# A change to a kernel

A Trainium2 kernel in raw Bass for eight cores. Each change is traced through the code before it is run; then its result is given, and at the end why.

## The inputs

From the reference program:

~~~python
kernel_name = 'mk_sandwich_d1_jaxref_2048_ee11a4'
def setup_inputs(seed: int = 0):
    np.random.seed(seed)
    _w = jnp.asarray
    def _L0_attn_setup():
        import jax, jax.numpy as jnp
        import numpy as np
        B, T, C = (4, 4096, 2048)
        def _scan_op(a, bb):
            g_i, v_i = a
            g_j, v_j = bb
            return (g_j * g_i, g_j * v_i + v_j)
        key = jax.random.key(seed)
        k1, k2 = jax.random.split(key)
        x = jax.random.normal(k1, (B, T, C), dtype=jnp.float32)
        W = jax.random.normal(k2, (2 * C, C), dtype=jnp.float32) * (1.0 / np.sqrt(C))
        b = jnp.zeros((2 * C,), dtype=jnp.float32)
        return {'x': x, 'W': W, 'b': b}
    _L0_attn_in = _L0_attn_setup()
    def _L0_ffn_setup():
        import jax, jax.numpy as jnp
        import numpy as np
        B, S, D, H = (8, 4096, 2048, 5120)
        def ternarize_weight(w):
            abs_mean = jnp.maximum(jnp.mean(jnp.abs(w)), 1e-05)
            thr = 0.7 * abs_mean
            one = jnp.ones((), dtype=w.dtype)
            q = jnp.where(w > thr, one, jnp.where(w < -thr, -one, jnp.zeros((), dtype=w.dtype)))
            return w + jax.lax.stop_gradient(q * abs_mean - w)
        key = jax.random.key(seed)
        k1, k2, k3 = jax.random.split(key, 3)
        x = jax.random.normal(k1, (B, S, D), dtype=jnp.float32)
        w_fc = jax.random.normal(k2, (H, D), dtype=jnp.float32) / np.sqrt(D).astype(np.float32)
        w_proj = jax.random.normal(k3, (D, H), dtype=jnp.float32) / np.sqrt(H).astype(np.float32)
        return {'x': x, 'w_fc': w_fc, 'w_proj': w_proj}
    _L0_ffn_in = _L0_ffn_setup()
    _d = {
        "L0_attn_x": _L0_attn_in["x"],
        "L0_attn_W": _L0_attn_in["W"],
        "L0_attn_b": _L0_attn_in["b"],
        "L0_ffn_w_fc": _L0_ffn_in["w_fc"],
        "L0_ffn_w_proj": _L0_ffn_in["w_proj"],
    }
    _x0 = _d["L0_attn_x"]
    _d["L0_attn_x"] = jax.random.normal(jax.random.fold_in(jax.random.key(seed), 1), (16, 2048, 2048), dtype=_x0.dtype)
    del _x0
    return _d
~~~

## The kernel

This version passes the check below. Parts that the changes do not touch are left out, as marked.

~~~python
import contextlib
import numpy as np
import concourse.bass as bass
import concourse.mybir as mybir
from concourse.bass_utils import run_bass_kernel_spmd
F32 = mybir.dt.float32
BF16 = mybir.dt.bfloat16
FP8 = mybir.dt.float8e4
AF = mybir.ActivationFunctionType
ALU = mybir.AluOpType
AX = mybir.AxisListType
T, C, D, H = 4096, 2048, 4096, 5120
SEQ = 2048
EPS = 1e-5
P = 128
KC = C // P
NP = C // P
CHA = 256
NA = T // CHA
TA = CHA // P
CHF = 512
NF = T // CHF
TF = CHF // P
HT = H // P
NCB = C // 512
# ... lines 26 to 32 stand in the diff
        self.sem, self.n, self.todo, self.seen = sem, 0, [], {}
    def wait(self, *marks):
        for m in marks:
            if m is None:
                continue
            sem, v = m
            if self.seen.get(sem.name, 0) >= v:
                continue
            self.seen[sem.name] = v
            self.todo.append(lambda e, sem=sem, v=v: e.wait_ge(sem, v))
    def do(self, f, *marks):
        self.wait(*marks)
        self.n += 1
        sem = self.sem
        self.todo.append(lambda e: f(e).then_inc(sem, 1))
        return (sem, self.n)
    def quiet(self, f, *marks):
        self.wait(*marks)
        self.todo.append(f)
    def dma(self, slot, f, *marks):
        self.wait(*marks)
        slot.n += 16
        sem, n = slot.sem, slot.n
        self.todo.append(lambda e: f(e).then_inc(sem, 16))
        return (sem, n)
# ... lines 58 to 60 left out
class Slot:
    def __init__(self, sem):
        self.sem, self.n = sem, 0
class op:
    @staticmethod
    def activation(*a, **k):
        return lambda e: e.activation(*a, **k)
    @staticmethod
    def bn_aggr(*a, **k):
        return lambda e: e.bn_aggr(*a, **k)
    @staticmethod
    def bn_stats(*a, **k):
        return lambda e: e.bn_stats(*a, **k)
    @staticmethod
    def copy(*a, **k):
        return lambda e: e.copy(*a, **k)
    @staticmethod
    def dma_start(*a, **k):
        return lambda e: e.dma_start(*a, **k)
    @staticmethod
    def matmul(*a, **k):
        return lambda e: e.matmul(*a, **k)
# ... lines 83 to 86 left out
    def scalar_tensor_tensor(*a, **k):
        return lambda e: e.scalar_tensor_tensor(*a, **k)
# ... lines 89 to 95 left out
    def tensor_scalar(*a, **k):
        return lambda e: e.tensor_scalar(*a, **k)
    @staticmethod
    def tensor_tensor(*a, **k):
        return lambda e: e.tensor_tensor(*a, **k)
    @staticmethod
    def tensor_tensor_scan(*a, **k):
        return lambda e: e.tensor_tensor_scan(*a, **k)
    @staticmethod
    def transpose(*a, **k):
        return lambda e: e.transpose(*a, **k)
def build_program():
    nc = bass.Bass("TRN2", target_bir_lowering=False)
    x_d = nc.dram_tensor("x", [T // P, P, C], F32, kind="ExternalInput").ap()
# ... lines 110 to 121 stand in the diff
    slots = lambda n, k: [Slot(sem(f"{n}{i}")) for i in range(k)]
    with est:
        PE, DVE, ACT, POOL, SP = (Line(sem("s_" + n)) for n in ("pe", "dve", "act", "pool", "sp"))
        def sb(stack, n, s, d):
            return stack.enter_context(nc.sbuf_tensor(n, s, d))
        bT = sb(est, "bT_sb", [P, D // P], F32)
        id32 = sb(est, "id32_sb", [P, P], F32)
        ones = sb(est, "ones", [P, P], F32)
        mhalf = sb(est, "mhalf", [P, 1], F32)
        amc = {n: sb(est, n, [P, 1], F32) for n in
               ("am_fc", "thr_fc", "nthr_fc", "am_pj", "thr_pj", "nthr_pj", "amsq_pj", "red")}
        acc = sb(est, "acc", [P, 80], F32)
        st1 = sb(est, "st1", [P, 24], F32)
        st2 = sb(est, "st2", [P, 24], F32)
        st4 = [sb(est, f"st4_{i}", [P, 24], F32) for i in range(2)]
# ... lines 137 to 147 stand in the diff
        bankB = [psB[:, i * 512:(i + 1) * 512] for i in range(4)]
        ra = contextlib.ExitStack()
        wt = sb(ra, "wt", [P, NP, 2, KC * P], BF16)
        xnT = [sb(ra, f"xnT{i}", [P, KC, CHA], BF16) for i in range(2)]
        gt = [sb(ra, f"gt{i}", [P, CHA], F32) for i in range(2)]
        vt = [sb(ra, f"vt{i}", [P, CHA], F32) for i in range(2)]
        NHT = 22
        hTr = sb(ra, "hTr", [P, NHT, CHA], F32)
        ra.close()
# ... lines 157 to 188 stand in the diff
        t_ones = DVE.do(op.memset(mhalf[:, :], -0.5))
        ring = {"A": 0}
        bank_free = {("A", i): None for i in range(4)} | {("B", i): None for i in range(4)}
        wt_read = {}
        x1_mark = {}
        xnT_mark = {k: [] for k in range(NA)}
        xnT_free = [None, None]
        xn1T_mark = {q: [] for q in range(NF)}
        xn1T_free = [None, None]
        free = {"xin": None, "xn": None, "nm1": None, "rs1": None, "rs2": None, "nm2": None,
                "xr": None, "rs4": None, "sc4": None, "bs4": None}
        def ln_stats(src, t_in):
            for j in range(4):
                t = DVE.do(op.bn_stats(st1[:, 6 * j:6 * j + 6], src[:, 512 * j:512 * j + 512]), t_in)
            t = DVE.do(op.bn_aggr(sm["mv1"][:, :], st1[:, :]), t, free["nm1"])
            t = DVE.do(op.tensor_scalar(out=s1["ve1"][:, :], in0=sm["mv1"][:, 1:2], scalar1=EPS,
                                        scalar2=None, op0=ALU.add), t)
            return POOL.do(op.tensor_tensor(out=s1["rs1"][:, :], in0=s1["ve1"][:, :], in1=mhalf[:, :],
                                            op=ALU.pow), t, t_ones, free["rs1"])
        def ln_norm(src, t_rs):
            t = DVE.do(op.scalar_tensor_tensor(
                out=s1["nm1"][:, :], in0=sm["mv1"][:, 0:1], scalar=-1.0, in1=s1["rs1"][:, :],
                op0=ALU.mult, op1=ALU.mult), t_rs, free["rs1"])
            t = ACT.do(op.activation(out=xn[:, :], in_=src[:, :], func=AF.Identity,
                                     bias=s1["nm1"][:, :], scale=s1["rs1"][:, :]), t, free["xn"])
            free["nm1"] = free["rs1"] = t
            return t
        def row_of(n):
            if n < T // P:
# ... lines 218 to 220 left out
            n -= T // P
            q, tt = divmod(n, TF)
            return (x1_d[n], n, xn1T[q % 2][:, :, tt * P:(tt + 1) * P], d_tr[q % 2],
                    lambda: xn1T_free[q % 2], xn1T_mark[q])
        def ln_transpose(n, t):
            _, _, dst, slot, dst_free, marks = row_of(n)
            t = SP.dma(slot, op.dma_start(out=dst, in_=xn[:, :], transpose=True), t, dst_free())
            free["xn"] = t
            marks.append(t)
        def ln_load(n):
            src, row, _, _, _, _ = row_of(n)
            return SP.dma(d_xin, op.dma_start(out=xin[:, :], in_=src), free["xin"],
                          None if row is None else x1_mark[row])
        def rows():
            last = 2 * (T // P)
            t_in = ln_load(TA)
            yield
            for n in range(TA, last):
                t = ln_stats(xin, t_in)
                yield
                t = ln_norm(xin, t)
                free["xin"] = t
                yield
                if n + 1 < last:
                    t_in = ln_load(n + 1)
# ... lines 246 to 252 stand in the diff
        nslab = [0]
        def slab_load(src, n=3):
            i = nslab[0] % n
            nslab[0] += 1
            t = SP.dma(d_w[i], op.dma_start(out=stage[i], in_=src), slab_free[i])
            return i, t
        acc_free = [None]
        phase = [""]
        half = [False]
        def abs_pass(srcs):
            phase[0] = "abs"
            ahead = []
            for n in range(len(srcs)):
                while len(ahead) < min(3, len(srcs) - n):
                    ahead.append(slab_load(srcs[n + len(ahead)]))
                i, t = ahead.pop(0)
                slab_free[i] = ACT.do(op.activation(out=stage[i], in_=stage[i], func=AF.Abs,
                                                    accum_out=acc[:, n:n + 1]), t, acc_free[0])
                yield
        def tern_pass(srcs, thr, nthr, dst, marks, share):
            phase[0] = "tern"
            ahead = []
            def lower(n, i, t):
                k = n % 3
                if share:
                    t = ACT.do(op.activation(out=qst[k][:, :], in_=stage[i], func=AF.Sign, scale=1.0 - 2.0 ** -24,
                                             bias=thr, saturate=False), t, q_free[k])
                return t
            def store(n, t):
                q_free[n % 3] = marks[n] = SP.dma(d_q[n % 3], op.dma_start(out=dst(n), in_=qst[n % 3][:, :]), t)
            low = done = None
            for n in range(len(srcs)):
                if done is not None:
                    store(n - 1, done)
                while len(ahead) < min(3, len(srcs) - n):
                    ahead.append(slab_load(srcs[n + len(ahead)]))
                i, t = ahead.pop(0)
                k = n % 3
                if share and low is not None:
                    t = DVE.do(op.scalar_tensor_tensor(
                        out=qst[k][:, :], in0=stage[i], scalar=thr, in1=qst[k][:, :],
                        op0=ALU.is_gt, op1=ALU.min, saturate=False), low)
                else:
                    t = DVE.do(op.tensor_scalar(
                        out=qst[k][:, :], in0=stage[i], scalar1=nthr, scalar2=-1.0,
                        op0=ALU.is_lt, op1=ALU.mult, saturate=False), t, q_free[k])
                    t = DVE.do(op.scalar_tensor_tensor(
                        out=qst[k][:, :], in0=stage[i], scalar=thr, in1=qst[k][:, :],
                        op0=ALU.is_gt, op1=ALU.add, saturate=False), t)
                slab_free[i] = done = t
                half[0] = True
                yield
                half[0] = False
                if ahead:
                    low = lower(n + 1, *ahead[0])
                yield
            store(len(srcs) - 1, done)
        def mean_abs(n, am, thr, nthr):
            t = DVE.do(op.tensor_reduce(out=amc["red"][:, :], in_=acc[:, 0:n], axis=AX.X, op=ALU.add),
                       (ACT.sem, ACT.n))
            acc_free[0] = t
            yield
            b = ring["A"] % 4
            ring["A"] += 1
            t = PE.do(op.matmul(bankA[b][:, 0:1], ones[:, :], amc["red"][:, :], start=True, stop=True),
                      t, t_ones, bank_free["A", b])
            yield
            t = DVE.do(op.tensor_scalar(out=amc[am][:, :], in0=bankA[b][:, 0:1], scalar1=1.0 / (H * C),
                                        scalar2=EPS, op0=ALU.mult, op1=ALU.max), t)
            bank_free["A", b] = t
            t = DVE.do(op.tensor_scalar(out=amc[thr][:, :], in0=amc[am][:, :], scalar1=0.7,
                                        scalar2=None, op0=ALU.mult), t)
            t = DVE.do(op.tensor_scalar(out=amc[nthr][:, :], in0=amc[thr][:, :], scalar1=-1.0,
                                        scalar2=None, op0=ALU.mult), t)
            DVE.wait(t)
            ACT.wait(t)
        def prep_fc():
            fcs = [wfc_d[ht, k] for ht in range(HT) for k in range(2)]
            yield from abs_pass(fcs)
# ... lines 332 to 346 stand in the diff
        def w_prefetch(n, depth):
            while len(w_ahead) < min(depth, len(w_todo) - n):
                a = w_todo[n + len(w_ahead)]
                w_ahead.append(slab_load(w_d[a[0], a[1], a[2]], NW))
        def w_load():
            for n, (j, r, k) in enumerate(w_todo):
                w_prefetch(n, NW)
                i, t = w_ahead.pop(0)
                dst = wt[:, j, r, k * 1024:(k + 1) * 1024]
                if r == 0:
                    t = DVE.do(op.tensor_copy(out=dst, in_=stage[i]), t)
                else:
                    t = ACT.do(op.copy(out=dst, in_=stage[i]), t)
                slab_free[i] = t
                w_mark[j, r, k] = t
                if k == 1:
                    yield
# ... lines 364 to 366 left out
        def gemm1(k, j):
            b = ring["A"] % 4
            ring["A"] += 1
            PE.wait(bank_free["A", b], *xnT_mark[k])
            for role in range(2):
                if k == 0:
                    PE.wait(w_mark[j, role, 0], w_mark[j, role, 1])
                for ct in range(KC):
                    f = op.matmul(
                        bankA[b][:, role * CHA:(role + 1) * CHA], wt[:, j, role, ct * P:(ct + 1) * P],
                        xnT[k % 2][:, ct, :], start=(ct == 0), stop=(ct == KC - 1))
                    if role == 1 and ct == KC - 1:
                        t = PE.do(f)
                    else:
                        PE.quiet(f)
# ... lines 382 to 385 left out
            t1 = ACT.do(op.activation(out=gt[n][:, :], in_=bankA[b][:, 0:CHA], func=AF.Sigmoid,
                                      bias=bT[:, j:j + 1]), t, t_const, gv_free[n])
            t = ACT.do(op.activation(out=vt[n][:, :], in_=bankA[b][:, CHA:2 * CHA], func=AF.Tanh,
                                     bias=bT[:, NP + j:NP + j + 1]), t)
# ... lines 390 to 404 left out
        def trans(k, tt, pairs):
            for j in pairs:
                i = (k * NP + j) % NHT
                PE.wait(hT_mark[k, j], *(bank_free["B", b] for b in range(4)), t_const)
# ... lines 409 to 413 left out
        def ln2(k):
            for tt in range(TA):
                row = k * TA + tt
                if tt == TA - 1:
                    trans(k, tt, range(NP))
                    yield
                t_x = POOL.dma(d_xr, op.dma_start(out=xr[:, :], in_=x_d[row]), free["xr"],
                               slab_free[3], slab_free[4])
                yield
                t = t_trans[k, tt]
                for j in range(4):
                    tb = DVE.do(op.bn_stats(st2[:, 6 * j:6 * j + 6], psB[:, 512 * j:512 * j + 512]), t)
                t = DVE.do(op.bn_aggr(sm["mv2"][:, :], st2[:, :]), tb)
                t = DVE.do(op.tensor_scalar(out=s1["ve2"][:, :], in0=sm["mv2"][:, 1:2], scalar1=EPS,
                                            scalar2=None, op0=ALU.add), t)
                t = POOL.do(op.tensor_tensor(out=s1["rs2"][:, :], in0=s1["ve2"][:, :], in1=mhalf[:, :],
                                             op=ALU.pow), t, t_ones, free["rs2"])
                yield
                tn = DVE.do(op.scalar_tensor_tensor(
                    out=s1["nm2"][:, :], in0=sm["mv2"][:, 0:1], scalar=-1.0, in1=s1["rs2"][:, :],
                    op0=ALU.mult, op1=ALU.mult), t, free["nm2"])
                t = DVE.do(op.scalar_tensor_tensor(
                    out=xr[:, :], in0=psB[:, :], scalar=s1["rs2"][:, :], in1=xr[:, :],
                    op0=ALU.mult, op1=ALU.add), t_x)
                for b in range(4):
                    bank_free["B", b] = t
                free["rs2"] = t
                yield
                t = ACT.do(op.activation(out=xr[:, :], in_=xr[:, :], func=AF.Identity,
                                         bias=s1["nm2"][:, :]), t)
                free["nm2"] = t
                DVE.wait(tn)
                x1_mark[row] = free["xr"] = POOL.dma(
                    d_st[0], op.dma_start(out=x1_d[row], in_=xr[:, :]), t)
                yield
        wq_mark = {}
        r_free = [None, None]
        hst_free = [None] * NST
        h_mark = {}
        def wq_load(g):
            wq_mark[g] = SP.dma(
                d_wq, op.dma_start(out=wq[:, 4 * g:4 * g + 4, :], in_=qfc_d[4 * g:4 * g + 4].rearrange("a p c -> p a c")),
                wt_read[4 + g], *(qfc_mark[8 * g + m] for m in range(8)))
        def fc(q, ht):
            b = ring["A"] % 4
            ring["A"] += 1
            bank = bankA[b]
            PE.wait(bank_free["A", b], wq_mark[ht // 4], *xn1T_mark[q])
            for ct in range(KC):
                f = op.matmul(bank, wq[:, ht, ct * P:(ct + 1) * P], xn1T[q % 2][:, ct, :],
                              start=(ct == 0), stop=(ct == KC - 1))
                if ct == KC - 1:
                    t = PE.do(f)
                else:
                    PE.quiet(f)
            fc_read[ht] = t
            if ht == HT - 1:
                xn1T_free[q % 2] = t
            r = rbuf[ht % 2]
            t = ACT.do(op.activation(out=r[:, :], in_=bank, func=AF.Relu, scale=amc["am_fc"][:, :]),
                       t, r_free[ht % 2])
            bank_free["A", b] = t
            g, s = divmod(ht, HG)
            i = (q * (HT // HG) + g) % NST
            t = ACT.do(op.activation(out=hst[i][:, :, s, :], in_=r[:, :].rearrange("p (a b) -> p a b", a=TF),
                                     func=AF.Square), t, hst_free[i])
            r_free[ht % 2] = t
            if s == HG - 1:
                hst_free[i] = h_mark[q, g] = POOL.dma(d_hs[i], op.dma_start(
# ... lines 483 to 533 stand in the diff
            m = POOL.do(op.tensor_tensor(out=s1["rs4"][:, :], in0=s1["ve4"][:, :], in1=mhalf[:, :],
                                         op=ALU.pow), m, t_ones, free["rs4"])
            m = DVE.do(op.tensor_scalar(out=s1["sc4"][:, :], in0=s1["rs4"][:, :],
                                        scalar1=amc["am_pj"][:, :], scalar2=None, op0=ALU.mult), m, free["sc4"])
            free["rs4"] = m
# ... lines 539 to 556 stand in the diff
                    return
        def drain(g):
# ... lines 559 to 565 stand in the diff
            while owed[0] >= 1.0:
                owed[0] -= 1.0
                step(g)
        t_a = SP.dma(d_xin, op.dma_start(out=xin[:, :], in_=x_d[0]))
        t_b = SP.dma(d_xb[0], op.dma_start(out=xr[:, :], in_=x_d[1]))
        w_prefetch(0, 3)
        wl = w_load()
        free["xin"] = t_a = ln_norm(xin, ln_stats(xin, t_a))
        ln_transpose(0, t_a)
        slab_free[3] = slab_free[4] = t_b = ln_norm(xr, ln_stats(xr, t_b))
        step(wl, 1)
        ln_transpose(1, t_b)
        step(wl, 1)
# ... lines 579 to 581 left out
        def back_slot(k, j):
            n = {0: 1, 3: 1, 4: 1, 5: 1, 7: 1, 8: 1, 10: 1, 11: 1}.get(j, 0)
# ... lines 584 to 589 left out
        for k in range(NA):
            last = k == NA - 1
            for j in range(NP):
# ... lines 593 to 596 left out
                if last:
                    if j == 2:
                        xn1T_free[0] = wt_read[1]
                    step(ROWS, {2: 2, 3: 1, 4: 2, 6: 1, 7: 1, 8: 2, 10: 1, 11: 1, 12: 2}.get(j, 0))
# ... lines 601 to 604 left out
                elif phase[0] != "tern":
                    if j not in (2, 8):
                        step(PREP)
                elif j in (0, 2, 5, 6, 9, 11, 12, 13, 14, 15):
                    step(PREP)
                if last and 5 <= j < 15:
                    wq_load(j - 5)
                tv = gemm1(k, j)
                if half[0]:
                    step(PREP)
                if k > 0:
                    back_late(j)
                scan(k, j, tv)
# ... lines 618 to 623 stand in the diff
                    back_slot(NA - 1, ht)
                    if ht == NP - 1:
                        a_end = (PE.sem, PE.n), (DVE.sem, DVE.n), (ACT.sem, ACT.n)
                if ht >= 2 and ht % 2 == 0 and ht <= 32:
                    step(ROWS)
                if q < NF - 1:
                    prep_steps(PREP2, 0.64)
# ... lines 631 to 640 stand in the diff
                if q < NF - 1:
# ... lines 642 to 666 stand in the diff
        with nc.Block() as block:
            @block.sync
            def _(e):
                SP.play(e)
            @block.tensor
            def _(e):
                PE.play(e)
            @block.vector
            def _(e):
                DVE.play(e)
            @block.scalar
            def _(e):
                ACT.play(e)
            @block.gpsimd
            def _(e):
                POOL.play(e)
    return nc
def kernel(L0_attn_x, L0_attn_W, L0_attn_b, L0_ffn_w_fc, L0_ffn_w_proj):
    f = lambda a: np.asarray(a, dtype=np.float32)
    x, W, b, wfc, wpj = map(f, (L0_attn_x, L0_attn_W, L0_attn_b, L0_ffn_w_fc, L0_ffn_w_proj))
# ... lines 687 to 693 stand in the diff
    in_maps = []
    for i in range(8):
        xs = c(x[2 * i:2 * i + 2]).reshape(T // P, P, C)
        in_maps.append(dict(x=xs, W=Wl, bT=bT, wfc=wfcl, wpj=wpjl, id32=id32))
    res = run_bass_kernel_spmd(nc, in_maps, core_ids=list(range(8)))
    outs = [np.asarray(r["out"]).reshape(2, SEQ, C) for r in res.results]
    return np.concatenate(outs, axis=0)
~~~

## The check

Each version is built for the chip and then run in the instruction-level simulator with its race detector on. The run must end, and the outputs must be finite and agree with the reference within bounds. A version can fail by a data race, a semaphore race, a deadlock, NaN or inf, wrong values, a read of memory that it has not written, or a refusal by the build. The simulator fills memory that was never written with NaN and refuses most reads of bytes that still belong to an earlier tile. The race detector takes semaphore waits and drains, with what follows from them, as order. Queue order serves between TensorE's matmuls and transposes, except in the row-tile case below; on another engine it does not order a compute instruction's write after an earlier compute instruction's read, whatever the distance. It also counts as data races, when nothing orders them, two engines on one PSUM bank and 32-partition quadrant, reads included; two matmuls from different row tiles of one tiling mode into one bank and quadrant; and two Pool instructions in which different Q7 cores both read or both write the same 16 partitions, the cores being counted from each operand's start partition. A wait on an engine's compute instruction covers its earlier compute instructions. Most reads of SBUF or PSUM bytes last written under another tensor's name are refused, padding included.

## Change 1, to the kernel above

~~~diff
--- before.py
+++ after.py
@@ -26,7 +26,8 @@
 HG = 4
 NW = 5
 NST = 3
-NH = 3
+NPC = 5
+HH = HT // 2
 QDT = FP8
 class Line:
     def __init__(self, sem):
@@ -110,12 +111,12 @@
     w_d = nc.dram_tensor("W", [NP, 2, 2, P, 8 * P], F32, kind="ExternalInput").ap()
     bT_d = nc.dram_tensor("bT", [P, D // P], F32, kind="ExternalInput").ap()
     wfc_d = nc.dram_tensor("wfc", [HT, 2, P, 8 * P], F32, kind="ExternalInput").ap()
-    wpj_d = nc.dram_tensor("wpj", [NCB, HT // 2, P, 2 * 512], F32, kind="ExternalInput").ap()
+    wpj_d = nc.dram_tensor("wpj", [2, HH, 2, P, 2 * 512], F32, kind="ExternalInput").ap()
     id32_d = nc.dram_tensor("id32", [P, P], F32, kind="ExternalInput").ap()
     out_d = nc.dram_tensor("out", [T // P, P, C], F32, kind="ExternalOutput").ap()
     x1_d = nc.dram_tensor("x1_s", [T // P, P, C], F32).ap()
     qfc_d = nc.dram_tensor("qfc_s", [HT, P, KC * P], QDT).ap()
-    qpj_d = nc.dram_tensor("qpj_s", [NCB, P, HT * 512], QDT).ap()
+    w7_d = nc.dram_tensor("w7_s", [7, P, 2, HH, 512], QDT).ap()
     h_d = nc.dram_tensor("h_s", [T // P, P, HT * P], BF16).ap()
     est = contextlib.ExitStack()
     sem = lambda n: est.enter_context(nc.semaphore(n))
@@ -137,11 +138,19 @@
         sm = {n: sb(est, n, [P, 2], F32) for n in ("mv1", "mv2", "mv4")}
         s1 = {n: sb(est, n, [P, 1], F32) for n in
               ("ve1", "rs1", "nm1", "ve2", "rs2", "nm2", "ve4", "rs4", "sc4", "bs4")}
-        xin = sb(est, "xin", [P, C], F32)
-        xn = sb(est, "xn", [P, C], BF16)
-        xr = sb(est, "xr", [P, C], F32)
-        slab = [sb(est, f"slab{i}", [P, 1024], F32) for i in range(3)]
-        qst = [sb(est, f"qst{i}", [P, 1024], QDT) for i in range(3)]
+        cm = contextlib.ExitStack()
+        xin = sb(cm, "xin", [P, C], F32)
+        xn = sb(cm, "xn", [P, C], BF16)
+        slab = [sb(cm, f"slab{i}", [P, 1024], F32) for i in range(3)]
+        xr = sb(cm, "xr", [P, C], F32)
+        qst = [sb(cm, f"qst{i}", [P, 1024], QDT) for i in range(3)]
+        cm.close()
+        cp = contextlib.ExitStack()
+        xb = [sb(cp, f"xb{i}", [P, C // 2], F32) for i in range(2)]
+        y = [sb(cp, f"y{i}", [P, C], F32) for i in range(2)]
+        hs1 = sb(cp, "hs1", [P, HH, P], BF16)
+        cp.close()
+        sb(est, "below", [P, 35 * 1024], FP8)
         psA = [est.enter_context(nc.psum_tensor(f"psA{i}", [P, 512], F32)) for i in range(4)]
         psB = est.enter_context(nc.psum_tensor("psB", [P, 2048], F32))
         bankA = [t[:, :] for t in psA]
@@ -157,32 +166,34 @@
         rf = contextlib.ExitStack()
         xn1T0 = sb(rf, "xn1T0", [P, KC, CHF], BF16)
         rbuf = [sb(rf, f"rbuf{i}", [P, CHF], F32) for i in range(2)]
-        hst = [sb(rf, f"hst{i}", [P, TF, HG, P], BF16) for i in range(NST)]
+        q4 = [sb(rf, f"q4_{i}", [P, 4, 512], QDT) for i in range(2)]
+        q5 = [sb(rf, f"q5_{i}", [P, 5, 512], QDT) for i in range(2)]
+        sb(rf, "gap", [P, 1024], FP8)
         wq = sb(rf, "wq", [P, HT, KC * P], QDT)
         xn1T1 = sb(rf, "xn1T1", [P, KC, CHF], BF16)
-        wpA = sb(rf, "wpA", [P, 2, HT, 512], QDT)
+        hst = [sb(rf, f"hst{i}", [P, TF, HG, P], BF16) for i in range(NST)]
         rf.close()
         xn1T = [xn1T0, xn1T1]
         rp = contextlib.ExitStack()
-        hb0 = sb(rp, "hb0", [P, HT * P], BF16)
-        sb(rp, "gap", [P, 22 * 1024], FP8)
-        wpB = sb(rp, "wpB", [P, 2, HT, 512], QDT)
-        hb = [hb0] + [sb(rp, f"hb{i}", [P, HT * P], BF16) for i in range(1, NH)]
-        y = [sb(rp, f"y{i}", [P, C], F32) for i in range(2)]
-        xq = sb(rp, "xq", [P, C], F32)
+        pc = [sb(rp, f"pc{i}", [P, HH, P], BF16) for i in range(3)]
+        hs0 = sb(rp, "hs0", [P, HH, P], BF16)
+        pc += [sb(rp, f"pc{i}", [P, HH, P], BF16) for i in range(3, NPC)]
+        w7 = {m: sb(rp, f"w7_{m}", [P, 2, HH, 512], QDT) for m in (1, 5, 7, 4, 2, 6, 3)}
         rp.close()
+        hsum = [hs0, hs1]
         d_c = slots("d_c", 1)[0]
         d_w = slots("d_slab", NW)
         d_xin = slots("d_xin", 1)[0]
         d_tr = slots("d_tr", 2)
         d_xr = slots("d_xr", 1)[0]
-        d_xb = slots("d_xb", 3)
-        d_st = slots("d_st", 3)
+        d_xb = slots("d_xb", 2)
+        d_st = slots("d_st", 2)
+        d_q7 = slots("d_q7", 2)
         d_q = slots("d_q", 3)
         d_wq = slots("d_wq", 1)[0]
         d_wp = slots("d_wp", 1)[0]
         d_hs = slots("d_hs", NST)
-        d_hb = slots("d_hb", NH)
+        d_pc = slots("d_pc", NPC)
         SP.dma(d_c, op.dma_start(out=bT[:, :], in_=bT_d[:, :]))
         t_const = SP.dma(d_c, op.dma_start(out=id32[:, :], in_=id32_d[:, :]))
         DVE.do(op.memset(ones[:, :], 1.0))
@@ -246,7 +257,7 @@
                 yield
                 ln_transpose(n, t)
                 yield
-        qfc_mark, qpj_mark = {}, {}
+        qfc_mark = {}
         stage = [s[:, :] for s in slab] + [xr[:, 0:1024], xr[:, 1024:2048]]
         slab_free = [None] * NW
         q_free = [None] * 3
@@ -332,15 +343,53 @@
             yield from mean_abs(80, "am_fc", "thr_fc", "nthr_fc")
             yield from tern_pass(fcs, amc["thr_fc"][:, :], amc["nthr_fc"][:, :],
                                  lambda n: qfc_d[n // 2][:, (n % 2) * 1024:(n % 2 + 1) * 1024], qfc_mark, True)
-        def prep_pj():
-            pjs = [wpj_d[cb, g] for cb in range(NCB) for g in range(HT // 2)]
+        q7_free = [None, None]
+        q7_done = []
+        def prep_pj(start):
+            pjs = [wpj_d[c, g, s] for c in range(2) for g in range(HH) for s in range(2)]
             yield from abs_pass(pjs)
             yield from mean_abs(80, "am_pj", "thr_pj", "nthr_pj")
             t = DVE.do(op.tensor_scalar(out=amc["amsq_pj"][:, :], in0=amc["am_pj"][:, :],
                                         scalar1=amc["am_pj"][:, :], scalar2=None, op0=ALU.mult))
-            DVE.wait(t)
-            yield from tern_pass(pjs, amc["thr_pj"][:, :], amc["nthr_pj"][:, :],
-                                 lambda n: qpj_d[n // 20][:, (n % 20) * 1024:(n % 20 + 1) * 1024], qpj_mark, False)
+            DVE.wait(t, start)
+            phase[0] = "tern"
+            ahead = []
+            def store(u, t):
+                k, c, g = u % 2, u // HH, u % HH
+                SP.dma(d_q7[k], op.dma_start(out=w7_d[0:2, :, c, g, :].rearrange("a p n -> p a n"),
+                                             in_=q4[k][:, 0::3, :]), t)
+                q7_free[k] = SP.dma(d_q7[k], op.dma_start(
+                    out=w7_d[2:7, :, c, g, :].rearrange("a p n -> p a n"), in_=q5[k][:, :, :]), t)
+            done = None
+            for n in range(len(pjs)):
+                if done is not None:
+                    store(n // 2 - 1, done)
+                    done = None
+                while len(ahead) < min(3, len(pjs) - n):
+                    ahead.append(slab_load(pjs[n + len(ahead)]))
+                i, t = ahead.pop(0)
+                k, h = (n // 2) % 2, n % 2
+                dst = q4[k][:, 2 * h:2 * h + 2, :].rearrange("p a n -> p (a n)")
+                t = DVE.do(op.tensor_scalar(
+                    out=dst, in0=stage[i], scalar1=amc["nthr_pj"][:, :], scalar2=-1.0,
+                    op0=ALU.is_lt, op1=ALU.mult, saturate=False), t, q7_free[k])
+                t = DVE.do(op.scalar_tensor_tensor(
+                    out=dst, in0=stage[i], scalar=amc["thr_pj"][:, :], in1=dst,
+                    op0=ALU.is_gt, op1=ALU.add, saturate=False), t)
+                slab_free[i] = t
+                if h == 1:
+                    half[0] = True
+                    yield
+                    half[0] = False
+                    DVE.do(op.tensor_tensor(out=q5[k][:, 0:2, :], in0=q4[k][:, 0::2, :], in1=q4[k][:, 1::2, :],
+                                            op=ALU.add, saturate=False), t)
+                    DVE.do(op.tensor_tensor(out=q5[k][:, 2:4, :], in0=q4[k][:, 0:2, :], in1=q4[k][:, 2:4, :],
+                                            op=ALU.subtract, saturate=False))
+                    done = DVE.do(op.tensor_tensor(out=q5[k][:, 4, :], in0=q4[k][:, 0, :], in1=q4[k][:, 3, :],
+                                                   op=ALU.add, saturate=False))
+                yield
+            store(2 * HH - 1, done)
+            q7_done.extend(q7_free)
         w_mark = {}
         w_todo = [(j, r, k) for j in range(NP) for r in range(2) for k in range(2)]
         w_ahead = []
@@ -483,51 +532,106 @@
                     out=h_d[q * TF:(q + 1) * TF, :, g * HG * P:(g + 1) * HG * P].rearrange("a p c -> p a c"),
                     in_=hst[i][:, :, :, :].rearrange("p a s b -> p a (s b)")), t)
         fc_read = {}
-        wp_mark = {}
-        wp = [wpA[:, 0], wpA[:, 1], wpB[:, 0], wpB[:, 1]]
-        def wp_load(cb, half, *marks):
-            n = HT // 2
-            wp_mark[cb, half] = SP.dma(
-                d_wp, op.dma_start(out=wp[cb][:, half * n:(half + 1) * n, :],
-                                   in_=qpj_d[cb][:, half * n * 512:(half + 1) * n * 512]),
-                *marks, *(qpj_mark[cb * 20 + half * 10 + m] for m in range(10)))
-        NTL = T // P
-        hb_mark, hb_free = {}, [None] * NH
-        xb = [xr, xin, xq]
-        xb_mark, xb_free = {}, [None] * 3
-        y_free = [None, None]
-        pj_done = {}
-        def hb_load(t):
-            q = t // TF
-            hb_mark[t] = SP.dma(d_hb[t % NH], op.dma_start(out=hb[t % NH][:, :], in_=h_d[t]),
-                                hb_free[t % NH], *(h_mark[q, g] for g in range(HT // HG)))
+        NPR = T // P // 2
+        w7_mark = {}
+        W7_AT = {2: 0, 5: 1, 6: 2, 7: 3, 4: 4, 3: 5, 1: 6}
+        pc_free = []
+        a_at, a_mark = {}, {}
+        s_free, s_mark, nsum = [None, None], {}, [0]
+        ring8 = [0]
+        y_free = [[], []]
+        xb_free, xb_mark, nxb = [None, None], {}, [0]
+        st4_free = [None, None]
+        def w7_load(m, *marks):
+            w7_mark[m] = SP.dma(d_wp, op.dma_start(out=w7[m][:, :, :, :], in_=w7_d[W7_AT[m]]), *marks, *q7_done)
+        def a_load(p, r, c):
+            i, marks = pc_free.pop(0)
+            t = 2 * p + r - 1
+            a_at[p, r, c] = i
+            a_mark[p, r, c] = SP.dma(d_pc[i], op.dma_start(
+                out=pc[i][:, :, :], in_=h_d[t][:, (c - 1) * HH * P:c * HH * P].rearrange("p (a b) -> p a b", a=HH)),
+                *marks, *(h_mark[t // TF, g] for g in range(HT // HG)))
+        def a_of(p, rc):
+            return pc[a_at[p, rc // 10, rc % 10]]
+        def a_sum(p, m, a, b, o):
+            i = nsum[0] % 2
+            nsum[0] += 1
+            t = DVE.do(op.tensor_tensor(out=hsum[i][:, :, :], in0=a_of(p, a)[:, :, :], in1=a_of(p, b)[:, :, :], op=o),
+                       a_mark[p, a // 10, a % 10], a_mark[p, b // 10, b % 10], s_free[i])
+            s_mark[p, m] = (i, t)
+            return t
+        def product(p, m, use):
+            raw = {3: 11, 4: 22}.get(m)
+            if raw:
+                lhs = a_of(p, raw)
+                PE.wait(a_mark[p, raw // 10, raw % 10])
+            else:
+                i, t = s_mark[p, m]
+                lhs = hsum[i]
+                PE.wait(t)
+            PE.wait(w7_mark[m])
+            for c in range(2):
+                n = ring8[0] % 8
+                ring8[0] += 1
+                key = ("AB"[n // 4], n % 4)
+                bank = (bankA + bankB)[n]
+                PE.wait(bank_free[key])
+                for ht in range(HH):
+                    f = op.matmul(bank, lhs[:, ht, :], w7[m][:, c, ht, :], start=(ht == 0), stop=(ht == HH - 1))
+                    if ht == HH - 1:
+                        t = PE.do(f)
+                    else:
+                        PE.quiet(f)
+                bank_free[key] = use(c, bank, t)
+            if not raw:
+                s_free[i] = t
+            return t
+        y_mark = {}
+        def y_at(r, h, c):
+            return y[r - 1][:, ((h - 1) * 2 + c) * 512:((h - 1) * 2 + c + 1) * 512]
+        def y_set(r, h, c, bank, t):
+            y_mark[r, h, c] = ACT.do(op.copy(out=y_at(r, h, c), in_=bank), t, *y_free[r - 1])
+            return y_mark[r, h, c]
+        def y_add(r, h, c, bank, t, how="add", last=False):
+            a, b, o = {"add": (bank, y_at(r, h, c), ALU.add), "sub": (y_at(r, h, c), bank, ALU.subtract),
+                       "rsub": (bank, y_at(r, h, c), ALU.subtract)}[how]
+            m = DVE.do(op.tensor_tensor(out=y_at(r, h, c), in0=a, in1=b, op=o), t, y_mark[r, h, c])
+            y_mark[r, h, c] = m
+            if last:
+                n = (h - 1) * 2 + c
+                y_mark[r, h, c] = DVE.do(op.bn_stats(st4[r - 1][:, 6 * n:6 * n + 6], y_at(r, h, c)), m, st4_free[r - 1])
+            return m
+        def use3(c, bank, t):
+            y_set(1, 2, c, bank, t)
+            return y_set(2, 2, c, bank, t)
+        def use1(c, bank, t):
+            m = y_set(1, 1, c, bank, t)
+            DVE.wait(m)
+            return y_add(2, 2, c, bank, t)
+        def use5(c, bank, t):
+            y_add(1, 2, c, bank, t, last=True)
+            return y_add(1, 1, c, bank, t, "sub")
+        def use7(c, bank, t):
+            return y_add(1, 1, c, bank, t)
+        def use4(c, bank, t):
+            m = y_set(2, 1, c, bank, t)
+            DVE.wait(m)
+            return y_add(1, 1, c, bank, t, "sub", last=True)
+        def use2(c, bank, t):
+            y_add(2, 1, c, bank, t, "rsub", last=True)
+            return y_add(2, 2, c, bank, t, "sub")
+        def use6(c, bank, t):
+            return y_add(2, 2, c, bank, t, last=True)
         def xb_load(t):
-            xb_mark[t] = SP.dma(d_xb[t % 3], op.dma_start(out=xb[t % 3][:, :], in_=x1_d[t]),
-                                xb_free[t % 3], x1_mark[t])
-        def pj(t, cb):
-            side = "BA"[t % 2]
-            bank = (bankA if side == "A" else bankB)[cb]
-            PE.wait(bank_free[side, cb], hb_mark[t])
-            for ht in range(HT):
-                if t == 0 and ht % (HT // 2) == 0:
-                    PE.wait(wp_mark[cb, ht // (HT // 2)])
-                f = op.matmul(bank, hb[t % NH][:, ht * P:(ht + 1) * P], wp[cb][:, ht, :],
-                              start=(ht == 0), stop=(ht == HT - 1))
-                if ht == HT - 1:
-                    m = PE.do(f)
-                else:
-                    PE.quiet(f)
-            if cb == NCB - 1:
-                hb_free[t % NH] = m
-            yt = y[t % 2]
-            m = ACT.do(op.copy(out=yt[:, cb * 512:(cb + 1) * 512], in_=bank), m, y_free[t % 2])
-            bank_free[side, cb] = m
-            return DVE.do(op.bn_stats(st4[t % 2][:, 6 * cb:6 * cb + 6], yt[:, cb * 512:(cb + 1) * 512]),
-                          m, st4_free[t % 2])
-        st4_free = [None, None]
-        def ln4(t, m, pieces):
-            m = DVE.do(op.bn_aggr(sm["mv4"][:, :], st4[t % 2][:, :]), m, free["bs4"])
-            st4_free[t % 2] = m
+            for i in range(2):
+                k = nxb[0] % 2
+                nxb[0] += 1
+                xb_mark[t, i] = SP.dma(d_xb[k], op.dma_start(out=xb[k][:, :], in_=x1_d[t][:, i * 1024:(i + 1) * 1024]),
+                                       xb_free[k], x1_mark[t])
+        def ln4(t, r, pieces):
+            m = DVE.do(op.bn_aggr(sm["mv4"][:, :], st4[r - 1][:, :]), *(y_mark[r, h, c] for h in (1, 2) for c in (0, 1)),
+                       free["bs4"])
+            st4_free[r - 1] = m
             m = DVE.do(op.tensor_scalar(out=s1["ve4"][:, :], in0=sm["mv4"][:, 1:2],
                                         scalar1=amc["amsq_pj"][:, :], scalar2=EPS,
                                         op0=ALU.mult, op1=ALU.add), m)
@@ -539,18 +643,51 @@
             mb = DVE.do(op.scalar_tensor_tensor(
                 out=s1["bs4"][:, :], in0=sm["mv4"][:, 0:1], scalar=-1.0, in1=s1["sc4"][:, :],
                 op0=ALU.mult, op1=ALU.mult), m, free["bs4"])
-            x = xb[t % 3]
-            w = C // pieces
-            for i in range(pieces):
-                c = slice(i * w, (i + 1) * w)
-                m = ACT.do(op.activation(out=x[:, c], in_=x[:, c], func=AF.Identity,
-                                         bias=s1["bs4"][:, :]), mb, xb_mark[t])
-                free["bs4"] = m
-                m = DVE.do(op.scalar_tensor_tensor(
-                    out=x[:, c], in0=y[t % 2][:, c], scalar=s1["sc4"][:, :], in1=x[:, c],
-                    op0=ALU.mult, op1=ALU.add), m)
-                y_free[t % 2] = free["sc4"] = m
-                xb_free[t % 3] = POOL.dma(d_st[t % 3], op.dma_start(out=out_d[t][:, c], in_=x[:, c]), m)
+            w = 1024 // pieces
+            for i in range(2):
+                x = xb[i]
+                for j in range(pieces):
+                    c = slice(j * w, (j + 1) * w)
+                    cy = slice(i * 1024 + j * w, i * 1024 + (j + 1) * w)
+                    m = ACT.do(op.activation(out=x[:, c], in_=x[:, c], func=AF.Identity,
+                                             bias=s1["bs4"][:, :]), mb, xb_mark[t, i])
+                    free["bs4"] = m
+                    m = DVE.do(op.scalar_tensor_tensor(
+                        out=x[:, c], in0=y[r - 1][:, cy], scalar=s1["sc4"][:, :], in1=x[:, c],
+                        op0=ALU.mult, op1=ALU.add), m)
+                    free["sc4"] = m
+                    xb_free[i] = POOL.dma(d_st[i], op.dma_start(out=out_d[t][:, cy], in_=x[:, c]), m)
+            y_free[r - 1] = [m]
+        def pair(p):
+            nxt = p + 1 < NPR
+            m3 = product(p, 3, use3)
+            if nxt:
+                a_load(p + 1, 1, 1)
+            a_sum(p, 5, 11, 12, ALU.add)
+            product(p, 1, use1)
+            xb_load(2 * p)
+            t = a_sum(p, 7, 12, 22, ALU.subtract)
+            pc_free.append((a_at[p, 1, 2], [t]))
+            product(p, 5, use5)
+            if nxt:
+                a_load(p + 1, 2, 2)
+            t2 = a_sum(p, 2, 21, 22, ALU.add)
+            product(p, 7, use7)
+            t = a_sum(p, 6, 21, 11, ALU.subtract)
+            pc_free.append((a_at[p, 1, 1], [t, m3]))
+            pc_free.append((a_at[p, 2, 1], [t]))
+            m4 = product(p, 4, use4)
+            pc_free.append((a_at[p, 2, 2], [m4, t2]))
+            ln4(2 * p, 1, 1)
+            if nxt:
+                a_load(p + 1, 1, 2)
+                a_load(p + 1, 2, 1)
+            product(p, 2, use2)
+            xb_load(2 * p + 1)
+            if nxt:
+                a_sum(p + 1, 1, 11, 22, ALU.add)
+            product(p, 6, use6)
+            ln4(2 * p + 1, 2, 1 if nxt else 2)
         def step(g, n=1):
             for _ in range(n):
                 if g is None or next(g, "end") == "end":
@@ -559,7 +696,6 @@
             for _ in g:
                 pass
         PREP = prep_fc()
-        PREP2 = prep_pj()
         owed = [0.0]
         def prep_steps(g, rate):
             owed[0] += rate
@@ -618,6 +754,7 @@
             back = ln2(k)
         drain(PREP)
         xn1T_free[1] = wt_read[NP - 1]
+        PREP2 = prep_pj(wt_read[NP - 1])
         for q in range(NF):
             for ht in range(HT):
                 if q == 0 and ht < NP:
@@ -631,10 +768,18 @@
                 else:
                     if ht == 0:
                         drain(PREP2)
-                    if ht % 4 == 1 and ht < 16:
-                        wp_load(ht // 8, (ht // 4) % 2, *a_end)
-                    if ht % 4 == 1 and ht >= 24:
-                        wp_load(2 + (ht - 24) // 8, (ht // 4) % 2, fc_read[HT // 2 - 1])
+                    if ht == 1:
+                        w7_load(3, *a_end)
+                        for r, c in ((1, 1), (2, 2), (1, 2)):
+                            a_load(0, r, c)
+                        pc_free += [(3, q7_done), (4, q7_done)]
+                        a_load(0, 2, 1)
+                    if ht == 11:
+                        w7_load(1, fc_read[9])
+                    if ht == 21:
+                        w7_load(5, fc_read[19])
+                    if ht == 31:
+                        w7_load(7, fc_read[29])
                 fc(q, ht)
                 if q == 0:
                     back_late(ht)
@@ -642,25 +787,17 @@
                     if half[0]:
                         step(PREP2)
             if q == NF - 2:
-                hb_free[0] = xn1T_free[0]
-            if q == NF - 1:
-                pass
+                pc_free += [(i, [xn1T_free[0]]) for i in range(3)]
         m_end = xn1T_free[1]
-        hb_free[1] = hb_free[2] = xb_free[2] = m_end
-        xb_free[0] = free["xr"]
-        xb_free[1] = free["xin"]
-        hb_load(0)
-        for t in range(3):
-            xb_load(t)
-        hb_load(1)
-        for t in range(NTL):
-            for cb in range(NCB):
-                m = pj(t, cb)
-                if cb == 0 and t + 2 < NTL:
-                    hb_load(t + 2)
-                if cb == 1 and t >= 1 and t + 2 < NTL:
-                    xb_load(t + 2)
-            ln4(t, m, 4 if t == NTL - 1 else 1)
+        w7_load(4, m_end)
+        w7_load(2, m_end, *hst_free)
+        w7_load(6, m_end, *hst_free)
+        xb_free = [free["xin"], free["xin"]]
+        y_free = [[free["xn"], *slab_free[:3]], [free["xn"], *slab_free[:3]]]
+        s_free = [(ACT.sem, ACT.n), free["xr"]]
+        a_sum(0, 1, 11, 22, ALU.add)
+        for p in range(NPR):
+            pair(p)
         for s in d_st:
             SP.wait((s.sem, s.n))
             POOL.wait((s.sem, s.n))
@@ -687,7 +824,7 @@
     c = np.ascontiguousarray
     Wl = c(W.reshape(2, NP, P, 2, 8, P).transpose(1, 0, 3, 5, 4, 2)).reshape(NP, 2, 2, P, 8 * P)
     wfcl = c(wfc.reshape(HT, P, 2, 8, P).transpose(0, 2, 4, 3, 1)).reshape(HT, 2, P, 8 * P)
-    wpjl = c(wpj.reshape(NCB, 512, HT // 2, 2, P).transpose(0, 2, 4, 3, 1)).reshape(NCB, HT // 2, P, 1024)
+    wpjl = c(wpj.reshape(2, 2, 512, 2, HH, P).transpose(1, 4, 3, 5, 0, 2)).reshape(2, HH, 2, P, 1024)
     bT = c(b.reshape(D // P, P).T)
     id32 = np.eye(P, dtype=np.float32)
     nc = build_program()
~~~

### Trace

1. The hunks in order.
- Constants: `NPC = 5`, `HH = 20`.
- DRAM: `wpj` becomes [2,20,2,P,1024]; `w7_d` replaces `qpj_d`.
- Stacks `cm` and `cp` alias under `below` (35 KiB): `xb`, `y`, `hs1` are new there.
- `rf` gains `q4`, `q5`, `gap` and moves `hst` last; `rp` holds `pc`, `hs0`, `w7`. New slots: `d_q7`, `d_pc`.
- `qpj_mark` is removed.
- `prep_pj(start)` builds seven Strassen weight operands.
- The projection becomes `product`, `a_sum`, `use*`, `pair`, on an eight-bank ring; `ln4` works in halves.
- Schedule: `w7_load`, `a_load`, initial free marks.
- Host layout of `wpjl`.

2. Layout in KiB per partition, taking allocation as sequential with no padding.
- `cm`: xin 0–8, xn 8–12, slabs 12–24, xr 24–32, qst 32–35, equal to `below`.
- `cp`: xb 0–8, y0 8–16, y1 16–24, hs1 24–29.
- `ra`: wt 0–128 (8 per j), xnT 128–144, gt/vt 144–148, hTr 148–170.
- `rf`: xn1T0 0–16, rbuf 16–20, q4 20–24, q5 24–29, gap 29–30, wq 30–110, xn1T1 110–126, hst 126–138.
- `rp`: pc0–2 0–15, hs0 15–20, pc3–4 20–30, then w7 at 20 each: m1 30–50, m5 50–70, m7 70–90, m4 90–110, m2 110–130, m6 130–150, m3 150–170.
The peak is 35+170 as before; the old `rf` was 16+4+12+80+16+40 = 168, under `ra`. No growth.

3. Does `wq_load(g)` still wait for the right `wt` block? Old wq began at 32, new at 30. Group g covers 30+8g to 38+8g, that is wt blocks 3+g and 4+g. It waits on `wt_read[4 + g]`; if that is the PE mark of `gemm1(k, j)` (set in omitted lines), it covers block 3+g, which PE read earlier.

4. `hst` at 126–138 overlaps wt[15] and both xnT. Its first write follows `fc(0,0)`'s matmul on PE, which comes after every `gemm1`. The xnT transposes were waited on by PE. Covered through the PE mark. q4/q5 lie over wt[2..3]; `DVE.wait(t, start)` with `wt_read[NP - 1]` orders them.

5. `prep_pj` on DVE. At h=0 the writer of `q4[k][:, 0:2]` is marked `slab_free[i]`; at h=1 the first op waits only on its load and `q7_free[k]`, but writes the disjoint `[2:4]`. The first `q5` op waits on `t`, the h=1 result, which covers the h=0 ops. The second and third `q5` ops have no marks, but the queue has already waited on `t`, and they write disjoint slices 2:4 and 4. Reuse: unit u+2 overwrites `q4[k]` after `q7_free[k]`. `store(u)` runs at n = 2u+2 before unit u+2 starts at 2u+4; the store waited on `done`, covering the DVE reads. Both DMAs share `d_q7[k]`: counts 16 and 32, and only 32 is waited on; the next pair issues after `done` of u+2, which follows that wait. Values 32, 64, … are unambiguous.

6. Weight algebra. `wpj.reshape(2,2,512,2,HH,P)` is (h, c, n, s, g, p), transposed to (c, g, s, p, h, n). Slab s gives B(s+1, h+1), so q4 = [B11, B12, B21, B22]. `0::3` stores B11, B22 at w7_d 0, 1: m2 = B11, m5 = B22. q5[0:2] = B11+B12, B21+B22 at 2, 3: m6, m7. q5[2:4] = B11−B21, B12−B22 at 4, 5: m4, m3. q5[4] = B11+B22: m1. Values up to ±2 are exact in fp8. m4 is the negated M4.

7. Output algebra, with N4 = −M4.
- C11: set M1, −M5, +M7, −N4: M1+M4−M5+M7, correct.
- C12: set M3, +M5, correct.
- C21: set N4, `rsub` gives M2 − N4 = M2+M4, correct.
- C22: set M3, +M1, −M2, +M6, correct.
Sums: m5 A11+A12, m7 A12−A22, m2 A21+A22, m6 A21−A11, m1 A11+A22. All match. The bf16 sums add one rounding; the bound is not printed.

8. PSUM readers. `use3` is ACT only. `use1` and `use4` put `DVE.wait(m)` between the ACT copy and the DVE read of the bank; the returned DVE mark implies both. `use5` and `use2` read twice on DVE and return the later mark. Each `tensor_tensor` has one PSUM input. Ring keys A0–B3 use `bank_free`, carried over from `fc` and `ln2`.

9. `w7` loads against old tenants. m3 over hTr waits on `a_end`. m1 (30–50) covers wq ht 0–9 at 2 KiB each: `fc_read[9]` of q=7; m5 `fc_read[19]`; m7 `fc_read[29]`; m4 `m_end`. m2 overlaps xn1T1 and hst0, m6 hst, xnT1, gt/vt and hTr: `m_end`, `*hst_free`, with `a_end` already waited on by SP. These match.

10. The semaphore of those loads. All seven use `d_wp`: m3 16, m1 32, m5 48, m7 64, m4 80, m2 96, m6 112. `product` runs `PE.wait(w7_mark[m])` in order 3, 1, 5, 7, 4, 2, 6, so the PE queue holds waits for 16, 32, 48, 64, 80, 96, 112. Is each increment ordered against its neighbours? m4, m2 and m6 are issued back to back on SP, held only by `m_end` and `hst_free`; none waits on the previous load's completion. m1 is issued after `fc_read[9]` with no wait on m3's completion either. The Trainium skill, DMA: Bandwidth & Descriptors, warns that with two DMAs in flight on one semaphore a wait can be filled by the later transfer's engines. The wait for 16 comes after `fc(7,39)`, when m1, m5 and m7 may have incremented in m3's place; the wait for 80 can be met by m2 or m6 while m4 is landing.

11. A constant of the passing code bears on this: old `pj` waited on `wp_mark` values 16…128 of the same `d_wp`, the eight loads likewise unchained, the first four held only by `a_end` and their `qpj_mark` waits, and `wq_mark` on `d_wq` is waited on at intermediate values, in unchanged code. That version passed. All these are 128-partition loads from the SP queue, using all 16 engines, and the same page states that each engine's increment lands after its earlier writes. That does not exclude mixed counts on the chip, but the check accepted this arrangement; the new loads have the same queue, slot and partition count. The suspicion stays open with low weight.

12. `pc` slots. At ht==1, `pc_free` = 0,1,2 with `xn1T_free[0]` (q=6 was xn1T0's last reader); then 3,4 with `q7_done`. Pair 0: A11→0, A22→1, A12→2, A21→3, free [4]. `a_load(1,1,1)` takes 4; A12's slot 2 is freed and taken by `a_load(1,2,2)`; slots 0, 3, 1 are freed, two taken, one left. The pattern repeats. Slot 2's mark (sum 7) covers sum 5; slot 0 has sum 6 and `m3`; A22's has `m4`, `t2`. `h_mark[0, g]` exists.

13. `hsum`. Sum order 1,5,7,2,6 alternates slots; each sum waits on `s_free[i]` from the product two back, recorded earlier in program order. hs0 over rbuf waits on the ACT count, which follows `fc(7,·)`; hs1 over xr waits on `free["xr"]`. Were xr still a `stage` later, only `NW` loads use it, and those are early.

14. `y` and `xb`. `y_free` starts with `free["xn"]` and the slab marks. y[1] is first rewritten by `use3` of p+1, waiting on `ln4`'s last DVE mark, which covers its `bn_stats`. `xb_load(2p+1)` follows `ln4(2p)`, which sets `xb_free`. The rebinding of `xb_free`, `y_free`, `s_free` is in the enclosing scope, so the closures see it. In the last `ln4`, `d_st[i]` is waited on only at its total. Four stats blocks fill `st4`'s 24 columns. No wait cycle appears: `xb_load(2p)` needs only the earlier `ln4(2p−2)`/`ln4(2p−1)` stores.

15. Weighing. Layout, algebra, banks and slot rings close on printed lines. The open items are the shared `d_wp` counts, accepted before in the same form, and bf16 rounding of the sums. The riskiest new access is the m1 load over `wq`, closed by `w7_load(1, fc_read[9])`. The forecast is a pass, with a semaphore race or an aliasing refusal as lesser possibilities.

Verdict before the run: it passes the check (chance of passing: 66 in 100).

### Result

The version failed with a semaphore race.

~~~text
SemaphoreRace: PE (I-16272) waits for semaphore $125 d_wp0 >= 32, which can be met by SP (I-1317) (incremented it to 32) and also by SP (I-1323) (incremented it to 80): on hardware the wait may pass after either.
~~~

## Trying a fix

Step 10 found this fault and step 11 discounted it. `product(0, 1, use1)` holds PE's `d_wp0 >= 32`; 32 is the m1 load, 80 the m4 load. Issued after `m_end`, m4 is ordered after neither that wait nor m1's completion. Each load needs its own semaphore; `d_wq` shares the pattern.

~~~diff
--- before.py
+++ after.py
@@ -191,6 +191,6 @@
         d_q7 = slots("d_q7", 2)
         d_q = slots("d_q", 3)
-        d_wq = slots("d_wq", 1)[0]
-        d_wp = slots("d_wp", 1)[0]
+        d_wq = slots("d_wq", HT // 4)
+        d_wp = slots("d_wp", 7)
         d_hs = slots("d_hs", NST)
         d_pc = slots("d_pc", NPC)
@@ -502,5 +502,5 @@
         def wq_load(g):
             wq_mark[g] = SP.dma(
-                d_wq, op.dma_start(out=wq[:, 4 * g:4 * g + 4, :], in_=qfc_d[4 * g:4 * g + 4].rearrange("a p c -> p a c")),
+                d_wq[g], op.dma_start(out=wq[:, 4 * g:4 * g + 4, :], in_=qfc_d[4 * g:4 * g + 4].rearrange("a p c -> p a c")),
                 wt_read[4 + g], *(qfc_mark[8 * g + m] for m in range(8)))
         def fc(q, ht):
@@ -544,5 +544,5 @@
         st4_free = [None, None]
         def w7_load(m, *marks):
-            w7_mark[m] = SP.dma(d_wp, op.dma_start(out=w7[m][:, :, :, :], in_=w7_d[W7_AT[m]]), *marks, *q7_done)
+            w7_mark[m] = SP.dma(d_wp[W7_AT[m]], op.dma_start(out=w7[m][:, :, :, :], in_=w7_d[W7_AT[m]]), *marks, *q7_done)
         def a_load(p, r, c):
             i, marks = pc_free.pop(0)
~~~

Each of the seven operand loads and ten `wq` loads now raises its own semaphore once, to 16, so no other load can meet a wait for it. `W7_AT` gives seven distinct indices and `g` runs from 0 to 9. Data dependences and space stay as they were. Fifteen semaphores are added, apparently within the 256 on the core, of which some are reserved. The remaining risk is a second fault in the new projection, or numerical error, which the early stop hid. Chance of passing: 80 in 100.

The patched version passed the check.

The run confirms that separate semaphores close the race; the patched version was not run on a chip. No order is added and no overlap given up, at fifteen more semaphores. "Each load needs its own semaphore" is too strong: an SP wait for the earlier load's mark before each later one would also do, at the cost of overlap. No run tested the `d_wq` hunk alone, and the check had named no race there.

## Why change 1 failed

Here a wait is safe from an increment it did not count only if that increment is ordered after the wait or after the counted ones, or an earlier wait already guarantees the counted transfer's completion. Earlier, `pj` waited first on `hb_mark[0]`, queued behind all eight `wp_load` calls; by the Trainium skill, DMA: Bandwidth & Descriptors, an engine's increment lands after its earlier writes, so all eight loads had landed before the first `wp_mark` wait. On a chip PE could read partly landed weights (not run).

The trace in hindsight. Step 10 reached the fault, with correct counts. Step 11 dismissed it: "the check accepted this arrangement; the new loads have the same queue, slot and partition count." It assumed that the old waits were equally exposed, without asking what protected them. The removed lines show `PE.wait(bank_free[side, cb], hb_mark[t])` ahead of every `wp_mark` wait. The new schedule puts three loads behind `m_end` and gives m1 no later-queued DMA mark on PE's path.

Step 10 also overstated the wait for 16: `product(0, 3, use3)` first waits on `a_mark[0, 1, 1]`, a load queued right after m3, which likely explains why 32 is the first wait reported. Step 15 ranked an admitted open race below a pass. Its other open item, bf16 rounding of the sums, stands unchanged in the patched version and stayed within the bounds.

To carry over. When a change moves or adds DMAs that share one semaphore and are waited on at intermediate counts, check that every increment a wait does not count is ordered after that wait or after the counted ones, or that an earlier wait already guarantees the counted transfer's completion. If the old code passed with a shared semaphore, find the wait or order that covered it and see whether the change removed it.
